# A change to a kernel

A Trainium2 kernel in Tile for eight cores. Each change is traced through the code before it is run; then its result is given, and at the end why.

## The inputs

From the reference program:

~~~python
kernel_name = 'mk_seq_postln_d1_jaxref_r4_a0f94d'
_drawn_inputs = setup_float32
def setup_float32(seed: int=0):
    np.random.seed(seed)
    _w = jnp.asarray
    def _L0_attn_setup():
        import math
        import jax, jax.numpy as jnp
        import numpy as np
        D = 256
        NH = 16
        DH = D // NH
        def _rope(q, k, base=10000.0):
            half = q.shape[-1] // 2
            freqs = jnp.arange(half, dtype=q.dtype) / half
            theta = 1.0 / base ** freqs
            t = jnp.arange(q.shape[-2], dtype=q.dtype)
            ang = t[:, None] * theta[None, :]
            cos = jnp.cos(ang)[None, None, :, :]
            sin = jnp.sin(ang)[None, None, :, :]
            def rot(x):
                x1, x2 = (x[..., :half], x[..., half:])
                return jnp.concatenate([x1 * cos - x2 * sin, x1 * sin + x2 * cos], axis=-1)
            return (rot(q), rot(k))
        key = jax.random.key(0)
        k1, k2, k3 = jax.random.split(key, 3)
        x = jax.random.normal(k1, (2, 512, D), dtype=jnp.float32)
        s = 1.0 / math.sqrt(D)
        W_qkv = jax.random.normal(k2, (D, 3 * D), dtype=jnp.float32) * s
        W_o = jax.random.normal(k3, (D, D), dtype=jnp.float32) * s
        return {'x': x, 'W_qkv': W_qkv, 'W_o': W_o}
    _L0_attn_in = _L0_attn_setup()
    def _L0_ffn_setup():
        import jax, jax.numpy as jnp
        import numpy as np
        IN_DIM = 256
        OUT_DIM = 256
        NUM_EXPERTS = 8
        TOP_K = 2
        key = jax.random.key(0)
        ks = jax.random.split(key, 5)
        s = 1.0 / np.sqrt(IN_DIM)
        x = jax.random.normal(ks[0], (4, 512, IN_DIM), dtype=jnp.float32)
        Wg = jax.random.uniform(ks[1], (IN_DIM, NUM_EXPERTS), jnp.float32, -s, s)
        bg = jnp.zeros((NUM_EXPERTS,), jnp.float32)
        We = jax.random.uniform(ks[2], (NUM_EXPERTS, OUT_DIM, IN_DIM), jnp.float32, -s, s)
        be = jax.random.uniform(ks[3], (NUM_EXPERTS, OUT_DIM), jnp.float32, -s, s)
        return {'x': x, 'Wg': Wg, 'bg': bg, 'We': We, 'be': be}
    _L0_ffn_in = _L0_ffn_setup()
    _d = {'L0_attn_x': _L0_attn_in['x'], 'L0_attn_W_qkv': _L0_attn_in['W_qkv'], 'L0_attn_W_o': _L0_attn_in['W_o'], 'L0_ffn_Wg': _L0_ffn_in['Wg'], 'L0_ffn_bg': _L0_ffn_in['bg'], 'L0_ffn_We': _L0_ffn_in['We'], 'L0_ffn_be': _L0_ffn_in['be']}
    _x0 = _d['L0_attn_x']
    _d['L0_attn_x'] = jax.random.normal(jax.random.fold_in(jax.random.key(0), 1), (16, 1024, 256), dtype=_x0.dtype)
    del _x0
    return _d
def setup_float32(seed=0):
    import zlib
    import numpy as np
    out = dict(_drawn_inputs(seed))
    spreads = {'L0_ffn_bg': (0.0, 0.1)}
    factors = {}
    for name, (base, spread) in spreads.items():
        noise = np.random.default_rng([zlib.crc32(name.encode()), seed]).standard_normal(out[name].shape)
        drawn = base * np.exp(spread * noise) if base else spread * noise
        out[name] = jnp.asarray(drawn.astype(out[name].dtype))
    for name, factor in factors.items():
        out[name] = (out[name] * factor).astype(out[name].dtype)
    return out
def setup_inputs():
    return {k: jnp.asarray(v).astype(jnp.bfloat16) for k, v in setup_float32(0).items()}
~~~

## The kernel

This version passes the check below.

~~~python
import numpy as np
import ml_dtypes
import concourse.bass as bass
import concourse.tile as tile
from concourse import mybir
from concourse.mybir import ActivationFunctionType as AF
from concourse.mybir import AluOpType as ALU
BF = mybir.dt.bfloat16
F32 = mybir.dt.float32
NB, T, D, NH, NE = 2, 1024, 256, 16, 8
NT = T // 128
ET = mybir.EngineType
ORDERED = {ET.PE, ET.DVE, ET.Activation, ET.Pool}
def input_shard_spec():
    return {"L0_attn_x": (("core_a", "core_b", "hbm"), None, None)}
def _const_table():
    p = np.arange(128)
    d = p % 16
    theta = 1.0 / (10000.0 ** ((d % 8) / 8.0))
    ang = np.arange(T)[None, :] * theta[:, None]
    cos = np.cos(ang)
    sin = np.where(d < 8, -1.0, 1.0)[:, None] * np.sin(ang)
    ident = np.eye(128)
    ix = np.zeros((128, 2, 136))
    ix[:, 0, 0:128] = ident
    ix[:, 1, 8:136] = ident
    small = np.concatenate([ident, ix.reshape(128, -1)], axis=1)
    even = ((p // 16) % 2 == 0).astype(np.float64)
    msk = np.stack([even, 1.0 - even], axis=1)
    return (
        np.concatenate([small, msk], axis=1).astype(ml_dtypes.bfloat16),
        np.concatenate([cos, sin], axis=1).astype(ml_dtypes.bfloat16),
    )
def kernel(tc, ins, outs):
    nc = tc.nc
    x_in, wqkv_in, wo_in = ins["L0_attn_x"], ins["L0_attn_W_qkv"], ins["L0_attn_W_o"]
    wg_in, bg_in, we_in, be_in = ins["L0_ffn_Wg"], ins["L0_ffn_bg"], ins["L0_ffn_We"], ins["L0_ffn_be"]
    out = outs[0]
    small_np, cs_np = _const_table()
    small_d = nc.inline_tensor(small_np, name="small_consts")
    cs_d = nc.inline_tensor(cs_np, name="rope_consts")
    PSUM = bass.MemoryType.PSUM
    with (
        tc.tile_pool(name="const", bufs=1) as cp,
        tc.tile_pool(name="work", bufs=5) as wp,
        tc.tile_pool(name="probs", bufs=32) as pp,
        tc.tile_pool(name="dram", bufs=1, space=bass.MemoryType.DRAM) as dp,
        tc.tile_pool(name="ps_s", bufs=3, space=PSUM) as ps_s,
        tc.tile_pool(name="ps_m", bufs=2, space=PSUM) as ps_m,
    ):
        wq = cp.tile([128, 2, 768], BF, name="wqkv")
        wsw = cp.tile([128, 2, 512], BF, name="wsw")
        sm = cp.tile([128, 128 + 272 + 2], BF, name="sm")
        cs = cp.tile([128, 2, T], BF, name="cs")
        wox = cp.tile([128, 2, 264], BF, name="wox")
        wo = cp.tile([128, 2, 256], BF, name="wo")
        wg = cp.tile([128, 2, NE], BF, name="wg")
        be = cp.tile([NE, D], BF, name="be")
        bgr = cp.tile([1, NE], BF, name="bgr")
        weT = cp.tile([128, 2, NE, D], BF, name="weT")
        xv = [x_in[b].rearrange("(t p) d -> p t d", p=128) for b in range(NB)]
        xs = {}
        for b, c in ((0, 0), (0, 1), (0, 2), (0, 3), (1, 0), (1, 1), (1, 2), (1, 3)):
            if c % 2 == 0:
                xt = pp.tile([128, 2, 2, D], BF, tag="p", name="x")
            xs[b, c] = xt[:, c % 2]
        we_nat = [pp.tile([128, 2, 2, D], BF, tag="p", name="we") for _ in range(4)]
        nc.sync.dma_start(out=xs[0, 0], in_=xv[0][:, 0:2, :])
        nc.scalar.dma_start(out=wq[:], in_=wqkv_in[:, :].rearrange("(k p) o -> p k o", p=128))
        nc.sync.dma_start(out=sm[:], in_=small_d[:, :])
        nc.scalar.dma_start(out=cs[:], in_=cs_d[:, :].rearrange("p (c t) -> p c t", c=2))
        for c in range(1, 4):
            nc.sync.dma_start(out=xs[0, c], in_=xv[0][:, 2 * c : 2 * c + 2, :])
        nc.sync.dma_start(out=wo[:], in_=wo_in[:, :].rearrange("(k p) o -> p k o", p=128))
        nc.sync.dma_start(out=wg[:], in_=wg_in[:, :].rearrange("(k p) e -> p k e", p=128))
        nc.sync.dma_start(out=be[:], in_=be_in[:, :])
        nc.sync.dma_start(out=bgr[:], in_=bg_in[:].unsqueeze(0))
        wev = we_in[:, :, :].rearrange("e (c p) i -> p e c i", p=128)
        for i in range(4):
            nc.sync.dma_start(out=we_nat[i][:], in_=wev[:, 2 * i : 2 * i + 2, :, :])
        for c in range(4):
            nc.sync.dma_start(out=xs[1, c], in_=xv[1][:, 2 * c : 2 * c + 2, :])
        ident = sm[:, 0:128]
        ix = sm[:, 128:400].rearrange("p (k o) -> p k o", k=2)
        mskb = sm[:, 400:402]
        msk = cp.tile([128, 2], F32, name="msk")
        neg1 = cp.tile([128, 128], BF, name="neg1")
        warm = cp.tile([128, 1], F32, name="warm")
        mhalf = cp.tile([128, 1], F32, name="mhalf")
        gs = cp.tile([128, 2, NE], F32, name="gs")
        nc.gpsimd.memset(neg1[:], -1.0)
        nc.gpsimd.memset(mhalf[:], -0.5)
        nc.vector.memset(warm[:], 0.0)
        nc.scalar.activation(warm[:], warm[:], AF.Exp)
        xT = [cp.tile([128, 2, T], BF, name=f"xT{b}") for b in range(NB)]
        qT = [cp.tile([128, 2, T], BF, name=f"qT{b}") for b in range(NB)]
        kM = [[cp.tile([128, 2, T], BF, name=f"k{m}{b}") for m in range(2)] for b in range(NB)]
        va = [cp.tile([128, NT, NH, 17], BF, name=f"va{b}") for b in range(NB)]
        for b in range(NB):
            nc.gpsimd.memset(va[b][:, :, :, 16:17], 1.0)
        rden = cp.tile([128, NB * NT, NH], F32, name="rden")
        obuf = cp.tile([128, NB * NT, D], BF, name="obuf")
        every = dp.tile([8, NB * NT, 128, D], BF, name="every")
        wv = wq[:, :, 0:512].rearrange("p k (h s d) -> p k h s d", s=2, d=8)
        sv = wsw[:].rearrange("p k (h s d) -> p k h s d", s=2, d=8)
        for k in range(2):
            nc.vector.tensor_copy(sv[:, k, :, 0, :], wv[:, k, :, 1, :])
            nc.vector.tensor_copy(sv[:, k, :, 1, :], wv[:, k, :, 0, :])
        nc.vector.tensor_copy(msk[:], mskb)
        def mtile(shape, dtype, name):
            return ps_m.tile(shape, dtype, tag="m", name=name)
        def rstd(dst, mv):
            nc.vector.tensor_scalar(out=dst[:], in0=mv[:, 1:2], scalar1=1e-5, scalar2=None, op0=ALU.add)
            nc.gpsimd.tensor_tensor(out=dst[:], in0=dst[:], in1=mhalf[:], op=ALU.pow)
        def qkv(b, c):
            early = b == 0 and c == 0
            eng = nc.vector if early else nc.gpsimd
            sl = slice(c * 256, (c + 1) * 256)
            yield 270, 330, 0
            tp = mtile([128, 2, 256], BF, "tp")
            for i in range(2):
                for k in range(2):
                    nc.tensor.transpose(tp[:, k, i * 128 : (i + 1) * 128], xs[b, c][:, i, k * 128 : (k + 1) * 128], ident)
            if early:
                nc.scalar.copy(xT[b][:, :, sl], tp[:])
            else:
                nc.vector.tensor_copy(xT[b][:, :, sl], tp[:])
            yield 530, 600, 1
            for g in range(2):
                for s in range(2):
                    ps = mtile([128, 2, 256], F32, "ab")
                    col = s * 256 + g * 128
                    for v, w in ((0, wq), (1, wsw)):
                        for k in range(2):
                            nc.tensor.matmul(ps[:, v, :], lhsT=w[:, k, col : col + 128], rhs=xT[b][:, k, sl], start=k == 0, stop=k == 1)
                    tt = wp.tile([128, 2, 256], BF, tag="rt", name="rt", bufs=3)
                    nc.vector.tensor_tensor(out=tt[:], in0=ps[:], in1=cs[:, :, sl], op=ALU.mult)
                    if s == 0:
                        eng.tensor_tensor(out=qT[b][:, g, sl], in0=tt[:, 0, :], in1=tt[:, 1, :], op=ALU.add)
                    else:
                        kr = wp.tile([128, 256], BF, tag="kr", name="kr", bufs=3)
                        eng.tensor_tensor(out=kr[:], in0=tt[:, 0, :], in1=tt[:, 1, :], op=ALU.add)
                        for m in range(2):
                            eng.tensor_scalar(out=kM[b][m][:, g, sl], in0=kr[:], scalar1=msk[:, m : m + 1], scalar2=None, op0=ALU.mult)
                    yield 530, 600, 0
            ps = mtile([128, 2, 256], F32, "vp")
            for i in range(2):
                t = 2 * c + i
                for k in range(2):
                    nc.tensor.matmul(ps[:, i, :], lhsT=xT[b][:, k, t * 128 : (t + 1) * 128], rhs=wq[:, k, 512:768], start=k == 0, stop=k == 1)
            nc.vector.tensor_copy(va[b][:, 2 * c : 2 * c + 2, :, 0:16], ps[:].rearrange("p i (h d) -> p i h d", d=16))
        def prep():
            for e in range(NE):
                yield 270, 330, 0
                tp = mtile([128, 2, 256], BF, "wt")
                for oc in range(2):
                    for k in range(2):
                        nc.tensor.transpose(tp[:, k, oc * 128 : (oc + 1) * 128], we_nat[e // 2][:, e % 2, oc, k * 128 : (k + 1) * 128], ident)
                nc.vector.tensor_copy(weT[:, :, e, :], tp[:])
        def prep_gate():
            yield 270, 700, 0
            woT = wp.tile([128, 2, 256], BF, name="woT", bufs=1)
            tp = mtile([128, 2, 256], BF, "wt")
            for oc in range(2):
                for k in range(2):
                    nc.tensor.transpose(tp[:, oc, k * 128 : (k + 1) * 128], wo[:, k, oc * 128 : (oc + 1) * 128], ident)
            nc.vector.tensor_copy(woT[:], tp[:])
            nc.vector.tensor_copy(wox[:, :, 0:128], wo[:, :, 0:128])
            nc.vector.tensor_copy(wox[:, :, 136:264], wo[:, :, 128:256])
            nc.vector.tensor_copy(ix[:, 0, 128:136], wg[:, 0, :])
            nc.vector.tensor_copy(ix[:, 1, 0:8], wg[:, 1, :])
            yield 110, 80, 1
            ps = mtile([128, 2, 2, NE], F32, "gp")
            for k in range(2):
                for oc in range(2):
                    nc.tensor.matmul(ps[:, 0, k, :], lhsT=woT[:, oc, k * 128 : (k + 1) * 128], rhs=wg[:, oc, :], start=oc == 0, stop=oc == 1)
            nc.vector.tensor_copy(wox[:, :, 128:136], ps[:, 0])
            yield 80, 80, 0
            ps = mtile([128, 2, NE], F32, "gp2")
            for k in range(2):
                nc.tensor.matmul(ps[:, 0, :], lhsT=neg1[:], rhs=wg[:, k, :], start=k == 0, stop=k == 1)
            nc.tensor.matmul(ps[:, 1, :], lhsT=neg1[0:1, :], rhs=bgr[0:1, :], start=True, stop=True)
            nc.vector.tensor_copy(gs[:], ps[:])
        def pv_work(b, t, P):
            yield 18 * (t + 1), 0, 0
            while longs[0]:
                yield 18 * (t + 1), 0, 1
            pv = mtile([128, NH, 17], F32, "pv")
            longs[0] += 1
            for hi, h in enumerate([0, 1, 2, 3, 8, 9, 10, 11, 4, 5, 6, 7, 12, 13, 14, 15]):
                g, j, par = h // 8, (h % 8) // 2, h % 2
                for kb in range(t + 1):
                    nc.tensor.matmul(pv[:, h, :], lhsT=P[kb][j // 2][:, j % 2, g * 2 + par, :], rhs=va[b][:, kb, h, :], start=kb == 0, stop=kb == t)
                if hi < NH - 1:
                    yield 18 * (t + 1), 0 if hi < NH - 2 else 630, 0
            bt = b * NT + t
            nc.vector.reciprocal(rden[:, bt, :], pv[:, :, 16])
            ybf = wp.tile([128, NH, 16], BF, name="ybf", bufs=8)
            nc.vector.tensor_tensor(out=ybf[:], in0=pv[:, :, 0:16], in1=rden[:, bt, :].unsqueeze(2).to_broadcast([128, NH, 16]), op=ALU.mult)
            longs[0] -= 1
            add(posts, post_work(b, t, ybf), 1)
        def post_work(b, t, ybf):
            bt = b * NT + t
            yield 140, 200, 0
            yf = ybf[:].rearrange("p h d -> p (h d)")
            tp = mtile([128, 2, 128], BF, "yt")
            for k in range(2):
                nc.tensor.transpose(tp[:, k, :], yf[:, k * 128 : (k + 1) * 128], ident)
            yT = wp.tile([128, 2, 128], BF, name="yT")
            nc.vector.tensor_copy(yT[:], tp[:])
            yield 420, 350, 1
            r = mtile([128, 264], F32, "r")
            tsl = slice(t * 128, (t + 1) * 128)
            for k in range(2):
                nc.tensor.matmul(r[:, k * 128 : k * 128 + 136], lhsT=xT[b][:, k, tsl], rhs=ix[:, k, :], start=k == 0, stop=False, skip_group_check=True)
            for k in range(2):
                nc.tensor.matmul(r[:], lhsT=yT[:, k, :], rhs=wox[:, k, :], start=False, stop=k == 1, skip_group_check=True)
            rb = wp.tile([128, 264], F32, name="rb")
            nc.vector.tensor_copy(rb[:], r[:])
            yield 0, 410, 0
            st = wp.tile([128, 2, 6], F32, name="st")
            mv = wp.tile([128, 2], F32, name="mv")
            rs = wp.tile([128, 1], F32, name="rs")
            nc.vector.bn_stats(st[:, 0, :], rb[:, 0:128])
            nc.vector.bn_stats(st[:, 1, :], rb[:, 136:264])
            yield 0, 100, 0
            nc.vector.bn_aggr(mv[:], st[:])
            yield 0, 100, 0
            rstd(rs, mv)
            x1 = wp.tile([128, 256], BF, name="x1")
            for k in range(2):
                nc.gpsimd.tensor_scalar(out=x1[:, k * 128 : (k + 1) * 128], in0=rb[:, k * 136 : k * 136 + 128], scalar1=mv[:, 0:1], scalar2=rs[:], op0=ALU.subtract, op1=ALU.mult)
            yield 0, 140, 0
            lg = wp.tile([128, NE], F32, name="lg")
            nc.vector.scalar_tensor_tensor(out=lg[:], in0=gs[:, 0, :], scalar=mv[:, 0:1], in1=rb[:, 128:136], op0=ALU.mult, op1=ALU.add)
            yield 0, 140, 1
            nc.vector.scalar_tensor_tensor(out=lg[:], in0=lg[:], scalar=rs[:], in1=gs[:, 1, :], op0=ALU.mult, op1=ALU.subtract)
            yield 0, 100, 0
            m8 = wp.tile([128, 8], F32, name="m8")
            nc.vector.max(m8[:], lg[:])
            yield 0, 100, 0
            nm = wp.tile([128, 1], F32, name="nm")
            nc.vector.tensor_scalar(out=nm[:], in0=m8[:, 0:1], scalar1=-1.0, scalar2=None, op0=ALU.mult)
            ge = wp.tile([128, NE], F32, name="ge")
            nc.scalar.activation(ge[:], lg[:], AF.Exp, bias=nm[:], scale=1.0)
            yield 0, 140, 1
            gsum = wp.tile([128, 1], F32, name="gsum")
            gw = wp.tile([128, NE], F32, name="gw")
            nc.vector.scalar_tensor_tensor(out=gw[:], in0=lg[:], scalar=m8[:, 1:2], in1=ge[:], op0=ALU.is_ge, op1=ALU.mult, accum_out=gsum[:])
            yield 0, 100, 0
            nc.vector.reciprocal(gsum[:], gsum[:])
            yield 0, 140, 0
            gb = wp.tile([128, NE], BF, name="gb")
            nc.vector.tensor_scalar(out=gb[:], in0=gw[:], scalar1=gsum[:], scalar2=None, op0=ALU.mult)
            yield 210, 330, 1
            x1p = mtile([128, 3, 128], BF, "x1p")
            for k in range(2):
                nc.tensor.transpose(x1p[:, k, :], x1[:, k * 128 : (k + 1) * 128], ident)
            nc.tensor.transpose(x1p[0:NE, 2, :], gb[:], ident)
            gT = wp.tile([NE, 128], BF, name="gT")
            nc.vector.tensor_copy(gT[:], x1p[0:NE, 2, :])
            x1T = wp.tile([128, 2, 128], BF, name="x1T")
            nc.vector.tensor_copy(x1T[:], x1p[:, 0:2, :])
            gd = dp.tile([NE, 128], BF, name=f"gd{bt}", tag=f"gd{bt}")
            nc.sync.dma_start(out=gd[:], in_=gT[:])
            G = wp.tile([128, NE, 128], BF, name="G")
            nc.sync.dma_start(out=G[:], in_=gd[:].unsqueeze(0).to_broadcast([128, NE, 128]))
            yield 0, 335, 4
            xg = wp.tile([128, NE, 2, 128], BF, name="xg", bufs=4)
            def scale(i):
                nc.vector.tensor_tensor(
                    out=xg[:, 2 * i : 2 * i + 2],
                    in0=x1T[:].unsqueeze(1).to_broadcast([128, 2, 2, 128]),
                    in1=G[:, 2 * i : 2 * i + 2, :].unsqueeze(2).to_broadcast([128, 2, 2, 128]),
                    op=ALU.mult,
                )
            scale(0)
            yield 0, 335, 0
            scale(1)
            yield 560, 335, 1
            finish_gen(prep_box[0])
            while longs[0]:
                yield 560, 335, 1
            yp = mtile([128, 256], F32, "yp")
            longs[0] += 1
            nc.tensor.matmul(yp[:], lhsT=gT[:], rhs=be[:], start=True, stop=False, skip_group_check=True)
            for k in range(2):
                nc.tensor.matmul(yp[:, k * 128 : (k + 1) * 128], lhsT=x1T[:, k, :], rhs=ident, start=False, stop=False, skip_group_check=True)
            for e in range(NE):
                for k in range(2):
                    nc.tensor.matmul(yp[:], lhsT=xg[:, e, k, :], rhs=weT[:, k, e, :], start=False, stop=e == NE - 1 and k == 1, skip_group_check=True)
                if e % 2 == 1 and e < NE - 1:
                    if e < 5:
                        scale(e // 2 + 2)
                    yield 530, 335, 0
            ac = wp.tile([128, 256], F32, name="ac")
            nc.vector.tensor_copy(ac[:], yp[:])
            longs[0] -= 1
            yield 0, 335, 0
            st2 = wp.tile([128, 6], F32, name="st2")
            mv2 = wp.tile([128, 2], F32, name="mv2")
            rs2 = wp.tile([128, 1], F32, name="rs2")
            nc.vector.bn_stats(st2[:], ac[:])
            yield 0, 100, 0
            nc.vector.bn_aggr(mv2[:], st2[:])
            yield 0, 100, 0
            rstd(rs2, mv2)
            nc.gpsimd.tensor_scalar(out=obuf[:, bt, :], in0=ac[:], scalar1=mv2[:, 0:1], scalar2=rs2[:], op0=ALU.subtract, op1=ALU.mult)
            done_tile(bt)
        groups = [(0, 2), (2, 4), (4, 6), (6, 8), (8, 10), (10, 12), (12, 14), (14, 15), (15, 16)]
        cc_box = []
        prep_box = []
        stores = []
        ov = out[:, :, :].rearrange("(r b) (t p) d -> r (b t) p d", b=NB, p=128)
        def flush_stores():
            while stores:
                lo, hi = stores.pop(0)
                nc.sync.dma_start(out=ov[:, lo:hi], in_=every[:, lo:hi])
        def done_tile(bt):
            for i, (lo, hi) in enumerate(groups):
                if hi - 1 == bt:
                    cc = cc_box[0]
                    inc = cc.remote_dma_broadcast_einops(every[:, lo:hi], obuf[:, lo:hi, :], remote_sem=cc.sems[i], repeat="R p t f -> S R t p f")
                    cc.wait_inc(cc.sems[i], inc, acquire=[every[:, lo:hi]])
                    flush_stores()
                    stores.append((lo, hi))
        units = [(b, t, kb) for b in range(NB) for t in range(NT) for kb in [t] + list(range(t))]
        unit = [0]
        pvq = []
        selects = []
        posts = []
        chores = []
        longs = [0]
        tok = [0, 0]
        def add(queue, gen, away=0):
            pe, dve, _ = next(gen)
            queue.append([gen, unit[0] + away, pe, dve])
        def advance(ent, queue):
            tok[0] -= ent[2]
            tok[1] -= ent[3]
            try:
                pe, dve, away = next(ent[0])
            except StopIteration:
                queue.remove(ent)
                return
            ent[2:] = [pe, dve]
            if away > 0:
                ent[1] = unit[0] + away
        def ready(ent):
            return ent[1] <= unit[0] and (tok[0] > 0 or ent[2] == 0) and (tok[1] > 0 or ent[3] == 0)
        def step(pe, dve):
            tok[0] = min(tok[0], 0) + pe
            tok[1] = min(tok[1], 0) + dve
            first = True
            moved = True
            pvn = 0
            while moved:
                moved = False
                for _ in range(4):
                    if pvq and pvn < 1000 and ready(pvq[0]):
                        pvn += pvq[0][2]
                        advance(pvq[0], pvq)
                        moved = True
                if first:
                    moved |= chore()
                    first = False
                for ent in posts[:4]:
                    if ready(ent):
                        advance(ent, posts)
                        moved = True
                if not moved:
                    moved = chore()
        def chore():
            for ent in chores[:2]:
                if ready(ent):
                    advance(ent, chores)
                    return True
            return False
        def finish_gen(gen):
            for _ in gen:
                pass
        with tc.collective(replica_groups=[list(range(8))], shared_outs=[every[:]], sems=len(groups)) as cc, tc.manual_schedule(engines=ORDERED):
            cc_box.append(cc)
            chunks = {(b, c): qkv(b, c) for b in range(NB) for c in range(4)}
            finish_gen(chunks[(0, 0)])
            gate = prep_gate()
            prep_box.append(prep())
            for gen in [gate, chunks[(0, 1)], chunks[(0, 2)], chunks[(0, 3)], prep_box[0], chunks[(1, 0)], chunks[(1, 1)], chunks[(1, 2)], chunks[(1, 3)]]:
                add(chores, gen)
            Ps = {}
            for u, (b, t, kb) in enumerate(units):
                unit[0] = u
                if u == 2:
                    finish_gen(gate)
                if kb == t and t % 2 == 0:
                    finish_gen(chunks[(b, t // 2)])
                st = [ps_s.tile([128, 2, 4, 128], F32, tag="s", name="s") for _ in range(2)]
                for gi in range(4):
                    g, par = gi // 2, gi % 2
                    for j in range(4):
                        rows = slice(32 * j, 32 * j + 32)
                        nc.tensor.matmul(
                            st[j // 2][:, j % 2, gi, :],
                            lhsT=kM[b][par][rows, g, kb * 128 : (kb + 1) * 128],
                            rhs=qT[b][rows, g, t * 128 : (t + 1) * 128],
                            start=True,
                            stop=True,
                        )
                P = []
                for p in range(2):
                    pt = pp.tile([128, 2, 4, 128], BF, tag="p", name="p")
                    nc.scalar.activation(pt[:], st[p][:], AF.Exp, scale=0.25)
                    if kb == t:
                        selects.append(pt)
                    P.append(pt)
                Ps.setdefault((b, t), {})[kb] = P
                if (kb == t - 1) or t == 0:
                    add(pvq, pv_work(b, t, Ps.pop((b, t))), 2 if t else 3)
                step(1300, 1750)
                for _ in range(2 if t < 2 else 1):
                    if selects:
                        pt = selects.pop(0)
                        nc.gpsimd.affine_select(out=pt[:], in_=pt[:], pattern=[[0, 8], [1, 128]], compare_op=ALU.is_ge, fill=0.0, base=0, channel_multiplier=-1)
            while posts or pvq or chores:
                unit[0] += 1
                step(1300, 1750)
            flush_stores()
~~~

## The check

Each version is built for the chip and then run in the instruction-level simulator with its race detector on. The run must end, and the outputs must be finite and agree with the reference within bounds. A version can fail by a data race, a semaphore race, a deadlock, NaN or inf, wrong values, a read of memory that it has not written, or a refusal by the build. The simulator fills memory that was never written with NaN and refuses most reads of bytes that still belong to an earlier tile. Tile gives a tile its slot at its first write; tiles of one tag take their slots in the order in which the code first writes them, while other ready work may be reordered; a deadlock over slots is found when the kernel is built.

## Change 1, to the kernel above

~~~diff
--- before.py
+++ after.py
@@ -16,15 +16,12 @@
 def _const_table():
     p = np.arange(128)
     d = p % 16
-    theta = 1.0 / (10000.0 ** ((d % 8) / 8.0))
+    theta = 1.0 / (10000.0 ** ((d // 2) / 8.0))
     ang = np.arange(T)[None, :] * theta[:, None]
     cos = np.cos(ang)
-    sin = np.where(d < 8, -1.0, 1.0)[:, None] * np.sin(ang)
+    sin = np.where(d % 2 == 0, -1.0, 1.0)[:, None] * np.sin(ang)
     ident = np.eye(128)
-    ix = np.zeros((128, 2, 136))
-    ix[:, 0, 0:128] = ident
-    ix[:, 1, 8:136] = ident
-    small = np.concatenate([ident, ix.reshape(128, -1)], axis=1)
+    small = ident
     even = ((p // 16) % 2 == 0).astype(np.float64)
     msk = np.stack([even, 1.0 - even], axis=1)
     return (
@@ -50,10 +47,11 @@
     ):
         wq = cp.tile([128, 2, 768], BF, name="wqkv")
         wsw = cp.tile([128, 2, 512], BF, name="wsw")
-        sm = cp.tile([128, 128 + 272 + 2], BF, name="sm")
+        wpm = cp.tile([128, 2, 512], BF, name="wpm")
+        sm = cp.tile([128, 128 + 2], BF, name="sm")
         cs = cp.tile([128, 2, T], BF, name="cs")
         wox = cp.tile([128, 2, 264], BF, name="wox")
-        wo = cp.tile([128, 2, 256], BF, name="wo")
+        wo = wox[:, :, 0:256]
         wg = cp.tile([128, 2, NE], BF, name="wg")
         be = cp.tile([NE, D], BF, name="be")
         bgr = cp.tile([1, NE], BF, name="bgr")
@@ -71,7 +69,7 @@
         nc.scalar.dma_start(out=cs[:], in_=cs_d[:, :].rearrange("p (c t) -> p c t", c=2))
         for c in range(1, 4):
             nc.sync.dma_start(out=xs[0, c], in_=xv[0][:, 2 * c : 2 * c + 2, :])
-        nc.sync.dma_start(out=wo[:], in_=wo_in[:, :].rearrange("(k p) o -> p k o", p=128))
+        nc.sync.dma_start(out=wo, in_=wo_in[:, :].rearrange("(k p) o -> p k o", p=128))
         nc.sync.dma_start(out=wg[:], in_=wg_in[:, :].rearrange("(k p) e -> p k e", p=128))
         nc.sync.dma_start(out=be[:], in_=be_in[:, :])
         nc.sync.dma_start(out=bgr[:], in_=bg_in[:].unsqueeze(0))
@@ -81,8 +79,7 @@
         for c in range(4):
             nc.sync.dma_start(out=xs[1, c], in_=xv[1][:, 2 * c : 2 * c + 2, :])
         ident = sm[:, 0:128]
-        ix = sm[:, 128:400].rearrange("p (k o) -> p k o", k=2)
-        mskb = sm[:, 400:402]
+        mskb = sm[:, 128:130]
         msk = cp.tile([128, 2], F32, name="msk")
         neg1 = cp.tile([128, 128], BF, name="neg1")
         warm = cp.tile([128, 1], F32, name="warm")
@@ -102,10 +99,12 @@
         obuf = cp.tile([128, NB * NT, D], BF, name="obuf")
         every = dp.tile([8, NB * NT, 128, D], BF, name="every")
         wv = wq[:, :, 0:512].rearrange("p k (h s d) -> p k h s d", s=2, d=8)
-        sv = wsw[:].rearrange("p k (h s d) -> p k h s d", s=2, d=8)
+        pv = wpm[:].rearrange("p k (h d s) -> p k h d s", s=2, d=8)
+        sv = wsw[:].rearrange("p k (h d s) -> p k h d s", s=2, d=8)
         for k in range(2):
-            nc.vector.tensor_copy(sv[:, k, :, 0, :], wv[:, k, :, 1, :])
-            nc.vector.tensor_copy(sv[:, k, :, 1, :], wv[:, k, :, 0, :])
+            for i in range(2):
+                nc.vector.tensor_copy(pv[:, k, :, :, i], wv[:, k, :, i, :])
+                nc.vector.tensor_copy(sv[:, k, :, :, i], wv[:, k, :, 1 - i, :])
         nc.vector.tensor_copy(msk[:], mskb)
         def mtile(shape, dtype, name):
             return ps_m.tile(shape, dtype, tag="m", name=name)
@@ -126,22 +125,34 @@
             else:
                 nc.vector.tensor_copy(xT[b][:, :, sl], tp[:])
             yield 530, 600, 1
-            for g in range(2):
+            kr = wp.tile([128, 2, 256], BF, tag="kr", name="kr", bufs=2)
+            if c < 2 and b == 0:
+                for s in range(2):
+                    for g in range(2):
+                        ps = mtile([128, 2, 256], F32, "ab")
+                        col = s * 256 + g * 128
+                        for v, w in ((0, wpm), (1, wsw)):
+                            for k in range(2):
+                                nc.tensor.matmul(ps[:, v, :], lhsT=w[:, k, col : col + 128], rhs=xT[b][:, k, sl], start=k == 0, stop=k == 1)
+                        tt = wp.tile([128, 2, 256], BF, tag="rt", name="rt", bufs=3)
+                        nc.vector.tensor_tensor(out=tt[:], in0=ps[:], in1=cs[:, :, sl], op=ALU.mult)
+                        dst = kr[:, g, :] if s else qT[b][:, g, sl]
+                        eng.tensor_tensor(out=dst, in0=tt[:, 0, :], in1=tt[:, 1, :], op=ALU.add)
+                        yield 530, 600, 0
+            else:
+                raws = []
                 for s in range(2):
                     ps = mtile([128, 2, 256], F32, "ab")
-                    col = s * 256 + g * 128
-                    for v, w in ((0, wq), (1, wsw)):
+                    for g in range(2):
+                        col = s * 256 + g * 128
                         for k in range(2):
-                            nc.tensor.matmul(ps[:, v, :], lhsT=w[:, k, col : col + 128], rhs=xT[b][:, k, sl], start=k == 0, stop=k == 1)
-                    tt = wp.tile([128, 2, 256], BF, tag="rt", name="rt", bufs=3)
-                    nc.vector.tensor_tensor(out=tt[:], in0=ps[:], in1=cs[:, :, sl], op=ALU.mult)
-                    if s == 0:
-                        eng.tensor_tensor(out=qT[b][:, g, sl], in0=tt[:, 0, :], in1=tt[:, 1, :], op=ALU.add)
-                    else:
-                        kr = wp.tile([128, 256], BF, tag="kr", name="kr", bufs=3)
-                        eng.tensor_tensor(out=kr[:], in0=tt[:, 0, :], in1=tt[:, 1, :], op=ALU.add)
-                        for m in range(2):
-                            eng.tensor_scalar(out=kM[b][m][:, g, sl], in0=kr[:], scalar1=msk[:, m : m + 1], scalar2=None, op0=ALU.mult)
+                            nc.tensor.matmul(ps[:, g, :], lhsT=wpm[:, k, col : col + 128], rhs=xT[b][:, k, sl], start=k == 0, stop=k == 1)
+                    raw = wp.tile([128, 2, 256], BF, tag="raw", name="raw", bufs=4)
+                    nc.vector.tensor_copy(raw[:], ps[:])
+                    swp = wp.tile([128, 2, 256], BF, tag="swp", name="swp", bufs=4)
+                    for i in range(2):
+                        nc.sync.dma_start(out=swp[i::2], in_=raw[1 - i :: 2])
+                    raws.append((raw, swp))
                     yield 530, 600, 0
             ps = mtile([128, 2, 256], F32, "vp")
             for i in range(2):
@@ -149,6 +160,22 @@
                 for k in range(2):
                     nc.tensor.matmul(ps[:, i, :], lhsT=xT[b][:, k, t * 128 : (t + 1) * 128], rhs=wq[:, k, 512:768], start=k == 0, stop=k == 1)
             nc.vector.tensor_copy(va[b][:, 2 * c : 2 * c + 2, :, 0:16], ps[:].rearrange("p i (h d) -> p i h d", d=16))
+            yield 0, 260, 0
+            if not (c < 2 and b == 0):
+                yield 0, 330, 3
+                tts = []
+                for s, (raw, swp) in enumerate(raws):
+                    tt = wp.tile([128, 2, 2, 256], BF, tag="rt2", name="rt2", bufs=2)
+                    for v, src in ((0, raw), (1, swp)):
+                        nc.vector.tensor_tensor(out=tt[:, v], in0=src[:], in1=cs[:, v : v + 1, sl].to_broadcast([128, 2, 256]), op=ALU.mult)
+                        if v == 0:
+                            yield 0, 330, 0
+                    eng.tensor_tensor(out=kr[:] if s else qT[b][:, :, sl], in0=tt[:, 0], in1=tt[:, 1], op=ALU.add)
+                    yield 0, 330 if s == 0 else 260, s
+            for m in range(2):
+                nc.vector.tensor_scalar(out=kM[b][m][:, :, sl], in0=kr[:], scalar1=msk[:, m : m + 1], scalar2=None, op0=ALU.mult)
+                if m == 0:
+                    yield 0, 260, 0
         def prep():
             for e in range(NE):
                 yield 270, 330, 0
@@ -165,16 +192,12 @@
                 for k in range(2):
                     nc.tensor.transpose(tp[:, oc, k * 128 : (k + 1) * 128], wo[:, k, oc * 128 : (oc + 1) * 128], ident)
             nc.vector.tensor_copy(woT[:], tp[:])
-            nc.vector.tensor_copy(wox[:, :, 0:128], wo[:, :, 0:128])
-            nc.vector.tensor_copy(wox[:, :, 136:264], wo[:, :, 128:256])
-            nc.vector.tensor_copy(ix[:, 0, 128:136], wg[:, 0, :])
-            nc.vector.tensor_copy(ix[:, 1, 0:8], wg[:, 1, :])
             yield 110, 80, 1
             ps = mtile([128, 2, 2, NE], F32, "gp")
             for k in range(2):
                 for oc in range(2):
                     nc.tensor.matmul(ps[:, 0, k, :], lhsT=woT[:, oc, k * 128 : (k + 1) * 128], rhs=wg[:, oc, :], start=oc == 0, stop=oc == 1)
-            nc.vector.tensor_copy(wox[:, :, 128:136], ps[:, 0])
+            nc.vector.tensor_copy(wox[:, :, 256:264], ps[:, 0])
             yield 80, 80, 0
             ps = mtile([128, 2, NE], F32, "gp2")
             for k in range(2):
@@ -212,29 +235,28 @@
             r = mtile([128, 264], F32, "r")
             tsl = slice(t * 128, (t + 1) * 128)
             for k in range(2):
-                nc.tensor.matmul(r[:, k * 128 : k * 128 + 136], lhsT=xT[b][:, k, tsl], rhs=ix[:, k, :], start=k == 0, stop=False, skip_group_check=True)
+                nc.tensor.matmul(r[:, k * 128 : k * 128 + 128], lhsT=xT[b][:, k, tsl], rhs=ident, start=k == 0, stop=False, skip_group_check=True)
+                nc.tensor.matmul(r[:, 256:264], lhsT=xT[b][:, k, tsl], rhs=wg[:, k, :], start=False, stop=False, skip_group_check=True)
             for k in range(2):
                 nc.tensor.matmul(r[:], lhsT=yT[:, k, :], rhs=wox[:, k, :], start=False, stop=k == 1, skip_group_check=True)
             rb = wp.tile([128, 264], F32, name="rb")
             nc.vector.tensor_copy(rb[:], r[:])
-            yield 0, 410, 0
-            st = wp.tile([128, 2, 6], F32, name="st")
+            yield 0, 335, 0
+            st = wp.tile([128, 6], F32, name="st")
             mv = wp.tile([128, 2], F32, name="mv")
             rs = wp.tile([128, 1], F32, name="rs")
-            nc.vector.bn_stats(st[:, 0, :], rb[:, 0:128])
-            nc.vector.bn_stats(st[:, 1, :], rb[:, 136:264])
+            nc.vector.bn_stats(st[:], rb[:, 0:256])
             yield 0, 100, 0
             nc.vector.bn_aggr(mv[:], st[:])
             yield 0, 100, 0
             rstd(rs, mv)
-            x1 = wp.tile([128, 256], BF, name="x1")
-            for k in range(2):
-                nc.gpsimd.tensor_scalar(out=x1[:, k * 128 : (k + 1) * 128], in0=rb[:, k * 136 : k * 136 + 128], scalar1=mv[:, 0:1], scalar2=rs[:], op0=ALU.subtract, op1=ALU.mult)
             yield 0, 140, 0
             lg = wp.tile([128, NE], F32, name="lg")
-            nc.vector.scalar_tensor_tensor(out=lg[:], in0=gs[:, 0, :], scalar=mv[:, 0:1], in1=rb[:, 128:136], op0=ALU.mult, op1=ALU.add)
-            yield 0, 140, 1
+            nc.vector.scalar_tensor_tensor(out=lg[:], in0=gs[:, 0, :], scalar=mv[:, 0:1], in1=rb[:, 256:264], op0=ALU.mult, op1=ALU.add)
+            yield 0, 460, 1
+            x1 = wp.tile([128, 256], BF, name="x1")
             nc.vector.scalar_tensor_tensor(out=lg[:], in0=lg[:], scalar=rs[:], in1=gs[:, 1, :], op0=ALU.mult, op1=ALU.subtract)
+            nc.vector.tensor_scalar(out=x1[:], in0=rb[:, 0:256], scalar1=mv[:, 0:1], scalar2=rs[:], op0=ALU.subtract, op1=ALU.mult)
             yield 0, 100, 0
             m8 = wp.tile([128, 8], F32, name="m8")
             nc.vector.max(m8[:], lg[:])
~~~

### Trace

1. Hunks in order.
- `_const_table`: frequency index `d // 2`, sign by `d % 2`, `ix` gone, `small` is 128 columns.
- Tiles: new `wpm` [128,2,512]; `sm` has 130 columns; `wo` becomes a view `wox[:, :, 0:256]`.
- Loads: the `wo` DMA target; `mskb = sm[:, 128:130]`.
- Weight permutation: four copies per k into `wpm` and `wsw`.
- `qkv`: `kr` [128,2,256] with bufs=2; chunks (0,0) and (0,1) keep the two-matmul form; the others use `raw`, `swp` (bufs=4), partition-swap DMAs and `rt2` (bufs=2). The mask multiply moves to VectorE at the end.
- `prep_gate`: four copies removed; gate columns go to `wox[:, :, 256:264]`.
- `post_work`: logits move to columns 256:264 of `r`, there is one `bn_stats`, and `x1` moves to VectorE.

2. Rotary layout. `pv` views `wpm` as (h d s), `wv` views `wq` as (h s d). New column 16h+2d+i holds old column 16h+8i+d. For p%16=5: i=1, d=2, frequency index 5//2=2, sign +1, so the row is x2·cos + x1·sin. For p%16=4: i=0, sign −1, x1·cos − x2·sin. `wsw` takes `wv[:, k, :, 1 - i, :]`, the partner. q and k are permuted alike, so each 16-long dot product is unchanged. The head mask uses `p // 16`, which the permutation leaves alone. V still reads `wq[:, k, 512:768]`. Copy operands are both [128,32,8].

3. Swap DMA. `swp[i::2]` from `raw[1 - i :: 2]`: i=0 fills partitions 0,2,..,126 from 1,3,..,127; i=1 fills the odd ones from the even ones. All 128 partitions are written, with no overlap between the two DMAs. Partition steps sit in dim 0, which is where the Trainium skill's DMA page says the DGE takes the partition from; the rest of each row is 512 contiguous elements. Do the VectorE reads of `swp` wait for both? They are tile accesses outside any critical section, so the semaphores are generated. `swp` = raw value of the partner partition (p^1), which matches what `wsw` computes.

4. Late multiply. `cs[:, v : v + 1, sl]` is [128,1,256], broadcast to [128,2,256] over g; cos and sin depend on p%16 only, so both g share them. `tt[:, 0]` = raw·cos, `tt[:, 1]` = swp·sin, and the sum goes to `qT[b][:, :, sl]` for s=0 or `kr[:]` for s=1. All operands are SBUF starting at partition 0, legal for GpSimd. The extra bf16 rounding of raw is of the same size as that already on `tt`.

5. PSUM in the late branch. `ps` is 2·256·4 = 2048 bytes, one bank. g=0 runs start/stop, then g=1's start clears the bank's bits but no data, and group g=0 is already closed. The tile is copied before the next yield, so this branch holds none of the two `m` slots across a yield.

6. Slots with interleaved generators. `chore` looks at `chores[:2]`, and `finish_gen` always forces the lowest unfinished chunk. At most two chunks are in flight. raw and swp: 2 per chunk, 4 slots. `kr`: 1 per chunk, 2 slots. `rt2`: a tile spans one yield (between v=0 and v=1), then the add follows in the same segment. Could chunk B write its second `rt2` while A's first is half done? That yield has away 0, and A precedes B in the list with the same token tests, so A advances first; and even otherwise a slot freed by B would serve. When chunk C begins, an earlier chunk's readers are already in the code, so its slot wait points backwards. DVE's kM waits for the Pool add, which waits for earlier DVE products: no cycle.

7. SP queue. The swap DMAs need `raw` from VectorE and freed `swp` slots, both from earlier code. Stores and cross-core waits belong to earlier output groups and do not depend on later swaps on another core. No cycle shows.

8. Are kM and qT complete before the scores read them? For `kb == t` and even t, `finish_gen(chunks[(b, t // 2)])` runs the generator to its end, now including both mask multiplies. Key block kb ≤ t lies in a chunk no later than t//2. In the early branch `kr[:, 0, :]` and `kr[:, 1, :]` are both written before `kr[:]` is read.

9. `wo` alias. The DMA writes `wox` columns 0:256, the transposes read them through `wo`, and `wox[:, :, 256:264]` is written from `ps[:, 0]`, [128,2,8]. `finish_gen(gate)` at u=2 precedes the first post: pv_work for t=0 is added at u=0 with away 3. All 264 columns have a writer before `rhs=wox[:, k, :]`. No `ix` use remains.

10. `r` accumulation. k=0: columns 0:128 with start, clearing the bits of the whole 2 KiB bank (the Trainium skill's PSUM page). Columns 256:264 with start=False find clear bits and overwrite. k=1: 128:256 overwrite, 256:264 add. Then two full 264-wide matmuls add. Result: x + y·Wo in 0:256, x·Wg + y·Wo·Wg in 256:264. The full width is 1056 bytes, within the bank.

11. Statistics and `x1`. `bn_stats` over `rb[:, 0:256]` into [128,6], the same form as `st2`. `lg` reads `rb[:, 256:264]`. `x1` reads `rb`, `mv`, `rs`, all written earlier, and is written before the transposes into `x1p`. (rb−mean)·rstd is unchanged.

12. Space, bytes per partition, rounded to 32. const: wq 3072, wsw 2048, wpm 2048, sm 288, cs 4096, wox 1056, wg 32, be 512, bgr 32, weT 8192, five small tiles 416, xT 8192, qT 8192, kM 16384, va 8704, rden 1024, obuf 8192: 72480. probs 32·2048 = 65536. work: kr 2048, raw 4096, swp 4096, rt 3072, rt2 4096, woT 1024, ybf 4096, yT 2560, rb 5280, ac 5120, x1 2560, x1T 2560, gT 1280, G 10240, xg 16384, thirteen small names 2080: 70592. Sum 208608 against about 208 KiB. It fits with about 4,200 to spare, if nothing unseen is reserved.

13. `p` slots. Does the new token pricing let P tiles pile up? Each step starts with min(tok,0) plus 1300 and 1750, and pvq is served first. A t=6 block costs 16·126 = 2016 PE tokens, about two units of the eight in t=7. Even with the x tiles of batch 1 and the we tiles all counted as held (6), 26 slots remain for 16 plus a short backlog. Late chunks charge PE less than before. The `longs` wait adds a few units at most; the exact order is not hand-derivable, but the margin is wide.

14. Weighing. No fault was found. Remaining doubts are the margin of about 4,200 bytes, the slot order under new pricing, and acceptance of the stepped partition slice. The riskiest new access is the VectorE read of `swp` after two strided DMAs; `nc.sync.dma_start(out=swp[i::2], in_=raw[1 - i :: 2])` over i=0,1 covers every partition and the tracked dependency orders it. The forecast is a pass.

Verdict before the run: it passes the check (chance of passing: 85 in 100).

### Result

The version passed the check.

## Why change 1 passed

A near version read memory that it had not written, or went out of bounds:

~~~text
concourse.bass_interp.WorkerFailure: Worker process crashed during simulation: 1 (exit code 1), 2 (exit code 1), 3 (exit code 1), 4 (exit code 1), 5 (exit code 1), 6 (exit code 1), 7 (exit code 1), 8 (exit code 1)
Worker 1 raised ValueError: swp_458: access pattern [[8192, 8], [1, 4096]] at element offset 0, with 2-byte elements, spans bytes [0, 8192) of each partition, counted from the tensor's first byte there, but the tensor's bytes there are [0, 1024). On trn2 a run past the end does not wrap into the next partition: it lands on whatever is allocated after the tensor in the same one. Keep the access inside the tensor, or allocate one tensor that covers the whole range
[cut]
~~~

From that version to this one (the hunks that bear on the fault; one other is left out):

~~~diff
--- before.py
+++ after.py
@@ -17,8 +17,8 @@
     p = np.arange(128)
     d = p % 16
-    theta = 1.0 / (10000.0 ** ((d % 8) / 8.0))
+    theta = 1.0 / (10000.0 ** ((d // 2) / 8.0))
     ang = np.arange(T)[None, :] * theta[:, None]
     cos = np.cos(ang)
-    sin = np.where(d < 8, -1.0, 1.0)[:, None] * np.sin(ang)
+    sin = np.where(d % 2 == 0, -1.0, 1.0)[:, None] * np.sin(ang)
     ident = np.eye(128)
     small = ident
@@ -99,8 +100,10 @@
         every = dp.tile([8, NB * NT, 128, D], BF, name="every")
         wv = wq[:, :, 0:512].rearrange("p k (h s d) -> p k h s d", s=2, d=8)
-        sv = wsw[:].rearrange("p k (h s d) -> p k h s d", s=2, d=8)
+        pv = wpm[:].rearrange("p k (h d s) -> p k h d s", s=2, d=8)
+        sv = wsw[:].rearrange("p k (h d s) -> p k h d s", s=2, d=8)
         for k in range(2):
-            nc.vector.tensor_copy(sv[:, k, :, 0, :], wv[:, k, :, 1, :])
-            nc.vector.tensor_copy(sv[:, k, :, 1, :], wv[:, k, :, 0, :])
+            for i in range(2):
+                nc.vector.tensor_copy(pv[:, k, :, :, i], wv[:, k, :, i, :])
+                nc.vector.tensor_copy(sv[:, k, :, :, i], wv[:, k, :, 1 - i, :])
         nc.vector.tensor_copy(msk[:], mskb)
         def mtile(shape, dtype, name):
@@ -129,5 +132,5 @@
                         ps = mtile([128, 2, 256], F32, "ab")
                         col = s * 256 + g * 128
-                        for v, w in ((0, wq), (1, wsw)):
+                        for v, w in ((0, wpm), (1, wsw)):
                             for k in range(2):
                                 nc.tensor.matmul(ps[:, v, :], lhsT=w[:, k, col : col + 128], rhs=xT[b][:, k, sl], start=k == 0, stop=k == 1)
@@ -144,15 +147,10 @@
                         col = s * 256 + g * 128
                         for k in range(2):
-                            nc.tensor.matmul(ps[:, g, :], lhsT=wq[:, k, col : col + 128], rhs=xT[b][:, k, sl], start=k == 0, stop=k == 1)
+                            nc.tensor.matmul(ps[:, g, :], lhsT=wpm[:, k, col : col + 128], rhs=xT[b][:, k, sl], start=k == 0, stop=k == 1)
                     raw = wp.tile([128, 2, 256], BF, tag="raw", name="raw", bufs=4)
                     nc.vector.tensor_copy(raw[:], ps[:])
-                    swd = dp.tile([128, 512], BF, name=f"swd{b}{c}{s}", tag=f"swd{b}{c}{s}")
                     swp = wp.tile([128, 2, 256], BF, tag="swp", name="swp", bufs=4)
-                    nc.sync.dma_start(out=swd[:], in_=raw[:].rearrange("p g t -> p (g t)"))
-                    for hs in range(2):
-                        nc.sync.dma_start(
-                            out=swp[:].rearrange("(h s d) g t -> h s d (g t)", s=2, d=8)[:, hs],
-                            in_=swd[:].rearrange("(h s d) f -> h s d f", s=2, d=8)[:, 1 - hs],
-                        )
+                    for i in range(2):
+                        nc.sync.dma_start(out=swp[i::2], in_=raw[1 - i :: 2])
                     raws.append((raw, swp))
                     yield 530, 600, 0
~~~

The easiest place to break was the partner swap of `raw` into `swp`. It holds because the new column order makes the rotary partner the adjacent partition (column 16h+2d+i), so `nc.sync.dma_start(out=swp[i::2], in_=raw[1 - i :: 2])` needs only one partition step, in dim 0, followed by 512 contiguous elements: 1024 bytes, exactly the tile's bytes in a partition.

The near version kept partners 8 partitions apart and wrote `swp[:].rearrange("(h s d) g t -> h s d (g t)", s=2, d=8)[:, hs]`. Its dim 0 steps 16 partitions (8192 elements), and d steps one partition in a later dim. The message shows `[[8192, 8], [1, 4096]]`: the 8×512 elements merged into a run of 4096, 8192 bytes against `[0, 1024)`. The rule is in the message and in the DMA skill page: the partition comes from dim 0 only, and a run past the end stays in the same partition.

The values stay right because `_const_table`, `wpm` and `wsw` moved to the same order: `d // 2`, `d % 2 == 0`, and the (h d s) views. q and k are permuted alike, V still reads `wq`.

On a chip. No chip run of this version is shown, and a pass in the simulator leaves that open.

The trace in hindsight. The forecast was right. Step 3 decided it: partition step in dim 0, both DMAs together covering 128 partitions; step 2 closed the matching column order.

Step 6 holds: `finish_gen(chunks[...])` also runs a generator directly, but only the lowest unfinished chunk, so the two-entry `chores[:2]` limit and 2 tiles per chunk still give 4.

Step 13 rested on a guess: "the exact order is not hand-derivable". Its 2016 recounts (16·18·7). The result settles the doubts on space, on slot order and on the stepped slice.

To carry over. When an SBUF-side DMA permutes partitions, check that dim 0 alone carries the partition step and later dims stay inside the tile's row; if data is reordered to allow that, check every table and weight view uses the same order.
